# Second-layer edge and self weights moved into PSUM bank 5, with hidden-row transposes confined to bank 4

A Trainium2 kernel in raw Bass, reviewed for correctness before it was run.

## The reference

~~~python
import numpy as np
import jax
import jax.numpy as jnp
def _softmax(x, axis=-1):
    return jax.nn.softmax(x, axis=axis)
def _gelu(x):
    return jax.nn.gelu(x, approximate=True)
def _silu(x):
    return jax.nn.silu(x)
def _sigmoid(x):
    return jax.nn.sigmoid(x)
def _layernorm(x, axis=-1, eps=1e-05):
    m = jnp.mean(x, axis=axis, keepdims=True)
    v = jnp.var(x, axis=axis, keepdims=True)
    return (x - m) / jnp.sqrt(v + eps)
def _scatter_add(tgt, idx, src, axis=0):
    return tgt.at[idx].add(src)
def _segment_sum(src, seg, n):
    return jax.ops.segment_sum(src, seg, n)
kernel_name = 'mk_adj_resnorm_d2_adj_r2_380c8d'
def setup_inputs(seed: int=0):
    np.random.seed(seed)
    _w = jnp.asarray
    def _rec_inputs():
        import jax
        import jax.numpy as jnp
        _gk = jax.random.key(seed)
        x = -0.0004776 + 1.001 * jax.random.normal(jax.random.fold_in(_gk, 1), (2048, 512), jnp.float32)
        _a = jax.random.bernoulli(jax.random.fold_in(_gk, 2), 0.00195312, (2048, 2048))
        _a = jnp.logical_or(_a, jnp.eye(2048, dtype=bool))
        _af = _a.astype(jnp.float32)
        adj = _af
        return (x, adj)
    x, adj = _rec_inputs()
    def _L0_gnn_setup():
        import jax, jax.numpy as jnp
        import numpy as np
        N, H, E, HEADS = (1500, 512, 10000, 8)
        DK = H // HEADS
        key = jax.random.key(seed)
        k1, k2, k3, k4 = jax.random.split(key, 4)
        inst_feature = jax.random.normal(k1, (N, H), dtype=jnp.float32)
        rel_pair_index = jax.random.randint(k2, (E, 2), 0, N, dtype=jnp.int64)
        agg = jnp.zeros((N, N), dtype=jnp.float32)
        agg = agg.at[rel_pair_index[:, 0], rel_pair_index[:, 1]].set(1.0)
        agg = agg.at[jnp.arange(N), jnp.arange(N)].set(1.0)
        std = float(np.sqrt(2.0 / (H + DK)))
        Wq = jax.random.normal(k3, (H, H), dtype=jnp.float32) * std
        Wk = jax.random.normal(k4, (H, H), dtype=jnp.float32) * std
        bq = jnp.zeros((H,), dtype=jnp.float32)
        bk = jnp.zeros((H,), dtype=jnp.float32)
        return {'inst_feature': inst_feature, 'aggregator_matrix': agg, 'rel_pair_index': rel_pair_index, 'Wq': Wq, 'bq': bq, 'Wk': Wk, 'bk': bk}
    _L0_gnn_all = _L0_gnn_setup()
    _L0_gnn_in = {k: v for k, v in _L0_gnn_all.items() if k in ('rel_pair_index', 'Wq', 'bq', 'Wk', 'bk')}
    del _L0_gnn_all
    def _L1_gnn_setup():
        import jax, jax.numpy as jnp
        import numpy as np
        N = 2048
        D_IN = 512
        H = 16
        DH = D_IN // H
        ALPHA = 0.2
        MASK_VAL = -65500.0
        key = jax.random.key(seed)
        ks = jax.random.split(key, 7)
        x = jax.random.normal(ks[0], (N, D_IN), dtype=jnp.float32)
        adj = jax.random.randint(ks[1], (N, N), 0, 2).astype(jnp.float32)
        s = 1.0 / np.sqrt(D_IN)
        W_seq = jax.random.normal(ks[2], (D_IN, D_IN), dtype=jnp.float32) * s
        a1 = jax.random.normal(ks[3], (DH,), dtype=jnp.float32) / np.sqrt(DH)
        a2 = jax.random.normal(ks[4], (DH,), dtype=jnp.float32) / np.sqrt(DH)
        W_out = jax.random.normal(ks[5], (D_IN, D_IN), dtype=jnp.float32) * s
        b_out = jax.random.normal(ks[6], (D_IN,), dtype=jnp.float32) * 0.01
        return {'x': x, 'adj': adj, 'W_seq': W_seq, 'a1': a1, 'a2': a2, 'W_out': W_out, 'b_out': b_out}
    _L1_gnn_all = _L1_gnn_setup()
    _L1_gnn_in = {k: v for k, v in _L1_gnn_all.items() if k in ('W_seq', 'a1', 'a2', 'W_out', 'b_out')}
    del _L1_gnn_all
    return {'x': x, 'adj': adj, 'L0_gnn_rel_pair_index': _L0_gnn_in['rel_pair_index'], 'L0_gnn_Wq': _L0_gnn_in['Wq'], 'L0_gnn_bq': _L0_gnn_in['bq'], 'L0_gnn_Wk': _L0_gnn_in['Wk'], 'L0_gnn_bk': _L0_gnn_in['bk'], 'L1_gnn_W_seq': _L1_gnn_in['W_seq'], 'L1_gnn_a1': _L1_gnn_in['a1'], 'L1_gnn_a2': _L1_gnn_in['a2'], 'L1_gnn_W_out': _L1_gnn_in['W_out'], 'L1_gnn_b_out': _L1_gnn_in['b_out']}
def reference(x, adj, L0_gnn_rel_pair_index, L0_gnn_Wq, L0_gnn_bq, L0_gnn_Wk, L0_gnn_bk, L1_gnn_W_seq, L1_gnn_a1, L1_gnn_a2, L1_gnn_W_out, L1_gnn_b_out):
    import jax
    import jax.numpy as jnp
    def _L0_gnn_ref(inst_feature, aggregator_matrix, rel_pair_index, Wq, bq, Wk, bk):
        import jax, jax.numpy as jnp
        import numpy as np
        N, H, E, HEADS = (1500, 512, 10000, 8)
        DK = H // HEADS
        n = inst_feature.shape[0]
        sub = rel_pair_index[:, 0]
        obj = rel_pair_index[:, 1]
        q = (inst_feature[sub] @ Wq.T + bq).reshape(-1, HEADS, DK)
        k = (inst_feature[obj] @ Wk.T + bk).reshape(-1, HEADS, DK)
        att = ((q * k).sum(-1) / np.sqrt(DK)).T.astype(inst_feature.dtype)
        scores = jnp.zeros((HEADS, n, n), dtype=inst_feature.dtype)
        scores = scores.at[:, sub, obj].set(att)
        mask = (1.0 - aggregator_matrix).astype(bool)
        scores = jnp.where(mask[None], -jnp.inf, scores)
        di = jnp.arange(n)
        scores = scores.at[:, di, di].set(1e-07)
        attn = jax.nn.softmax(scores, axis=2)
        aggregator_factor = attn.sum(axis=0) / HEADS
        return aggregator_factor @ inst_feature
    def _L1_gnn_ref(x, adj, W_seq, a1, a2, W_out, b_out):
        import jax, jax.numpy as jnp
        import numpy as np
        N = 2048
        D_IN = 512
        H = 16
        DH = D_IN // H
        ALPHA = 0.2
        MASK_VAL = -65500.0
        seq = (x @ W_seq).reshape(N, H, DH)
        score1 = jnp.einsum('nhd,d->hn', seq, a1)
        score2 = jnp.einsum('nhd,d->hn', seq, a2)
        scores = score1[:, :, None] + score2[:, None, :]
        scores = jax.nn.leaky_relu(scores, negative_slope=ALPHA)
        scores = scores + (1.0 - adj)[None, :, :] * MASK_VAL
        attn = jax.nn.softmax(scores, axis=-1)
        hidden = jnp.einsum('hij,jhd->ihd', attn, seq).reshape(N, D_IN)
        hidden = hidden @ W_out + b_out
        return jax.nn.elu(hidden)
    x = _layernorm(x + _L0_gnn_ref(x, adj, L0_gnn_rel_pair_index, L0_gnn_Wq, L0_gnn_bq, L0_gnn_Wk, L0_gnn_bk), axis=-1)
    x = _layernorm(x + _L1_gnn_ref(x, adj, L1_gnn_W_seq, L1_gnn_a1, L1_gnn_a2, L1_gnn_W_out, L1_gnn_b_out), axis=-1)
    return x
_drawn_inputs = setup_inputs
def setup_inputs(seed=0):
    import zlib
    import numpy as np
    out = dict(_drawn_inputs(seed))
    spreads = {'L0_gnn_bq': (0.0, 2.0), 'L0_gnn_bk': (0.0, 2.0)}
    factors = {'L0_gnn_Wq': 54.134, 'L0_gnn_Wk': 74.306, 'L1_gnn_b_out': 7.141}
    for name, (base, spread) in spreads.items():
        noise = np.random.default_rng([zlib.crc32(name.encode()), seed]).standard_normal(out[name].shape)
        drawn = base * np.exp(spread * noise) if base else spread * noise
        out[name] = jnp.asarray(drawn.astype(out[name].dtype))
    for name, factor in factors.items():
        out[name] = (out[name] * factor).astype(out[name].dtype)
    return out
~~~

## The kernel before

This version passed the check below.

Parts that the change does not touch are left out, as marked.

~~~python
from contextlib import ExitStack
import numpy as np
import concourse.bass as bass
from concourse import mybir
ALU = mybir.AluOpType
ACT = mybir.ActivationFunctionType
X = mybir.AxisListType.X
F32 = mybir.dt.float32
F16 = mybir.dt.float16
BF16 = mybir.dt.bfloat16
I32 = mybir.dt.int32
P = 128
class Stage:
    def __init__(self, sem, steps):
        self.sem, self.n, self.at = sem, len(steps), {s: i for i, s in enumerate(steps)}
    def after(self, turn, step):
        return turn * self.n + (self.at[step] + 1)
def two_layer_graph_attention(nc, x, adj, pairs, Wq, bq, Wk, bk, W_seq, a1, a2, W_out, b_out, out):
    N, D = x.shape
    E = pairs.shape[0]
    NB = N // P
    KT = D // P
    H0, H1 = 8, 16
    D0, D1 = D // H0, D // H1
    HW = D1 + 1
    ROW = H1 * HW
    HALF = ROW // 2
    SLOPE, EPS, SELF = 0.2, 1e-5, 1e-7
    LONE = float(np.exp(-SELF))
    TC = E // P
    TAIL = E - TC * P
    T = TC + 1
    CH = 8
    KE = 4
    GE = KE + 1
    GR = 3
    KW = 18 + 32
    FEW = 3
    FAR = 5.0e6
    NONE = 1.0e9
    FEWER = P // 2
    LAST = NB - 4
    SENT = 11
    AGAIN = ((0, 4), (4, 6), (6, 10), (10, 16))
    assert N * N < FAR < 2 ** 23
    with ExitStack() as ctx:
        def sb(name, shape, dt=F32):
            return ctx.enter_context(nc.sbuf_tensor(name, shape, dt))
        def sem(name):
            return ctx.enter_context(nc.semaphore(name))
# ... lines 51 to 123 left out
        ps = ctx.enter_context(nc.psum_tensor("ps", [P, 8, 512], F32))
# ... lines 125 to 128 left out
        WT = part(arenaA, 0, [2, KT, D])
# ... lines 130 to 170 left out
        owner = nc.dram_tensor("owner", (N * N, 1), F32).ap()
        mtab = nc.dram_tensor("mtab", (N, H0), F32).ap()
        wtab = nc.dram_tensor("wtab", (N, 9), F32).ap()
        seqtab = nc.dram_tensor("seqtab", (N, ROW), F32).ap()
        etab = nc.dram_tensor("etab", (2, H1, N), F32).ap()
# ... lines 176 to 212 left out
        NCH = -(-T // CH)
# ... lines 214 to 235 left out
                      + ["rd", "hid", "end"])
        L_pe = Stage(sem("L_pe"), [f"j{j}" for j in range(NB)])
        c_eb = sem("c_eb")
        cnt_made, cnt_summed, bad_made, bad_summed, flag_made = (
            sem(n) for n in ("cnt_made", "cnt_summed", "bad_made", "bad_summed", "flag_made"))
        span_made, keys_spread, keys_saved, edges_made = (
            sem(n) for n in ("span_made", "keys_spread", "keys_saved", "edges_made"))
        tab_store, e_arg, e_exp, e_mul, e_agg, e_rec, e_hid = (
            sem(n) for n in ("tab_store", "e_arg", "e_exp", "e_mul", "e_agg", "e_rec", "e_hid"))
        e_gather = [sem(f"e_gather{k}") for k in range(GR)]
        sp_arg = sem("sp_arg")
        e_first = [sem("e_first0"), sem("e_first1")]
        s1_split, mxe_made = sem("s1_split"), sem("mxe_made")
        self_arg, self_made, self_exp, self_kept = (sem(n) for n in ("self_arg", "self_made", "self_exp", "self_kept"))
        own_laid, e_own, hot_made, late_link = (sem(n) for n in ("own_laid", "e_own", "hot_made", "late_link"))
        e_link = sem("e_link")
        opened = sem("opened")
        e_cap, stat, z_sum = sem("e_cap"), sem("stat"), sem("z_sum")
        def every_tile(eng, body, count):
            with eng.Fori(0, T) as u:
                with eng.If(u * P < count):
                    body(u)
        def misfits(eng):
            eng.wait_ge(flag_made, 1)
            return eng.value_load(badi[0:1, 0:1], min_val=0, max_val=4 * P)
        def how_many(eng):
            eng.wait_ge(nv_made, 1)
            return eng.value_load(nvali[0:1, 0:1], min_val=0, max_val=T * P)
        def parts_of(b):
            return ((0, FEW), (FEW, GE)) if b == 0 else ((0, GE),)
        def lots_of(b):
            return tuple((k, k + 1) for k in range(GE)) if b == 0 else ((0, 2), (2, GE))
        def weighed(b, k):
            before_b = sum(len(lots_of(a)) for a in range(b))
            return before_b + 1 + [lo <= k < hi for lo, hi in lots_of(b)].index(True)
        def bank(n, width=512):
            return ps[:, n, 0:width]
        RB = ps[:, 5:8, :].rearrange("p a b -> p (a b)")[:, 0:10 * P].rearrange("p (r e) -> p r e", r=10)
        R0 = ps[:, 6:8, :].rearrange("p a (r e) -> p (a r) e", e=P)
        NW = 2 * KT
        def x_again(b):
            return x_soon[:, b, :] if b < 4 else x_late[:, b, :]
        def turn_banks(b):
            k = 2 * (b % 2)
            return ps[:, k:k + 2, :].rearrange("p a c -> p (a c)").bitcast(F16).rearrange("p (j i) -> p j i", j=NB)
        def last_half(c):
            return bank((7, 0)[c])[:, c * D // 2:(c + 1) * D // 2]
        def half_bank(n):
            return ps[:, (2, 3, 6)[n % 3], 0:D // 2 + H1]
        def sent(b):
            return 16 * ((b - SENT) // 2 + 1)
        rows_of = part(arenaA, 0, [NB, ROW])
        seq = part(arenaA, 0, [NB, H1, HW])
        hid = rows_of[:, :, 0:D]
        x1 = ax
        HC = D // 2 + H1
# ... lines 292 to 315 left out
        G = part(spare, 6144, [GR, GE * H1, HW])
# ... lines 317 to 321 left out
        s2 = seq[:, :, :, D1]
        gm = sb("gm", [P, 3, H1])
        M2 = sb("M2", [P, H1])
        EF = part(arenaB, 3 * N + NB * (D1 + 1), [4, NB, H1])
        Fh = part(arenaB, 7696, [2, NB])
        rden = part(arenaB, 7728, [2, 8])
        z = part(scores, NB * 2 * H1, [2, NB, H1])
        Wo = part(spare, 0, [KT, D])
        hT = part(spare, 2048, [2, KT, P])
        zt = part(spare, 3072, [2, D])
        ze = part(spare, 4096, [2, D])
        zt2 = part(spare, 5120, [2, D])
        bo_at = 6144 + GR * GE * ROW
        bo = part(spare, bo_at, [D])
        sa = part(arenaB, 2 * NB * GE * H1, [4, NB, H1])
        selfp = part(arenaB, 2 * NB * GE * H1 + 4 * NB * H1, [NB, H1])
        block = ctx.enter_context(nc.Block())
        @block.sync
        def _(sp):
            def load_row(b):
                if b >= 2:
                    sp.wait_ge(row_cast, b - 1)
                sp.dma_start(arow[:, b % 2, :], adj[b * P:(b + 1) * P, :]).then_inc(c_row[b % 2], 16)
            def load_x(q):
                sp.dma_start(x_in[:, 4 * q:4 * q + 4, :],
                             x[4 * q * P:4 * (q + 1) * P, :].rearrange("(b p) d -> p b d", p=P)).then_inc(c_x[q], 16)
            sp.wait_ge(cleared, 1)
            sp.dma_start(pr[:, 0:TC, :], pairs[0:TC * P, :].rearrange("(p t) c -> p t c", p=P)).then_inc(c_pr, 16)
            sp.dma_start(pr[0:TAIL, TC, :], pairs[TC * P:E, :]).then_inc(c_pr, 16)
            load_row(0)
            load_x(0)
# ... lines 353 to 364 left out
            sp.dma_start(Wse, W_seq.rearrange("(b p) d -> p b d", p=P)).then_inc(c_we, 16)
            sp.dma_start(a12[:, 0, :], a1.rearrange("(o d) -> o d", o=1).to_broadcast([P, D1])).then_inc(c_a12, 16)
            sp.dma_start(a12[:, 1, :], a2.rearrange("(o d) -> o d", o=1).to_broadcast([P, D1])).then_inc(c_a12, 16)
            def send_row(b):
                sp.wait_ge(row_cast, b + 1)
# ... lines 370 to 390 left out
            for q, (lo, hi) in enumerate(AGAIN[1:]):
                sp.dma_start(x_late[:, lo:hi, :],
                             x[lo * P:hi * P, :].rearrange("(b p) d -> p b d", p=P)).then_inc(again[q + 1], 16)
            count = how_many(sp)
            with sp.If(FEWER < count):
# ... lines 396 to 439 left out
        def _(pool):
            g = nc.gpsimd
            g.memset(ident[:], 0.0).then_inc(masks, 1)
            g.memset(ones[:], 1.0).then_inc(masks, 1)
            g.memset(bias[:, 0:1], SELF).then_inc(masks, 1)
# ... lines 445 to 458 left out
            pool.wait_ge(masks, 10)
            g.tensor_copy(identh[:], ident[:]).then_inc(masks, 1)
            pool.wait_ge(idx_made, 1)
            for t in range(T):
# ... lines 463 to 524 left out
            with pool.If(misfit < 1):
                pool.wait_ge(tab_store, 16 * NB)
                for b in range(NB):
                    if b % 4 == 0:
                        pool.wait_ge(edges_made, b // 4 + 1)
                    if b >= GR:
                        pool.wait_ge(e_agg, b - GR + 1)
                    for k in range(GE):
                        landed = e_first[k // FEW] if b == 0 else e_gather[b % GR]
# ... lines 534 to 538 left out
        def _(pe):
            t = nc.tensor
            pe.wait_ge(masks, 11)
            def turn_rows(b):
# ... lines 543 to 545 left out
                for j in range(NB):
                    ins = t.transpose(turn_banks(b)[:, j, :], arowh[:, b % 2, j * P:(j + 1) * P], identh[:])
                    if j % 8 == 7:
                        ins.then_inc(row_turned, 1)
            def multiply(b, lo, hi):
                if lo == 0 and b < SENT:
                    pe.wait_ge(row_evac, 2 * (b + 1))
# ... lines 553 to 597 left out
            def pair_rows():
# ... lines 599 to 604 left out
                pe.wait_ge(ue_made, 1)
                t.transpose(ps[:, 1, 0:P], Ue[:], ident[:]).then_inc(rows_made, 1)
            def pair_sums():
                pe.wait_ge(u_saved, 1)
# ... lines 609 to 623 left out
            Q = NB // 4
# ... lines 625 to 653 left out
            def loop_a(u):
                D_, M_, S_ = A_dve, A_pe, A_act
# ... lines 656 to 719 left out
                        pe.wait_ge(s12_saved, n - 2)
                    for k in range(KT):
                        ins = t.matmul(half_bank(n), xT[:, b % 2, k, :], Wx[:, k, s, :], start=(k == 0),
                                       stop=(k == KT - 1))
                    ins.then_inc(seq_made, 1)
            def spread_keys(b):
                pe.wait_ge(span_made, b + 1)
                pe.wait_ge(s1_split, b + 1)
                if b >= 1:
                    pe.wait_ge(keys_saved, b)
                for k in range(KE):
                    ins = t.matmul(ps[:, 7, k * KW:(k + 1) * KW], span[:, b % 2, k * P:(k + 1) * P], ek[:, b, :],
                                   start=True, stop=True, skip_group_check=True)
                ins.then_inc(keys_spread, 1)
            def turn_hidden(b):
                if b >= 2:
                    pe.wait_ge(h_evac, b - 1)
                for k in range(KT):
                    ins = t.transpose(bank(4 + b % 2)[:, k * P:(k + 1) * P], hid[:, b, k * P:(k + 1) * P], ident[:])
                ins.then_inc(h_turned, 1)
            def project(b):
                if b == 0:
                    pe.wait_ge(o_load, 32)
                pe.wait_ge(bias_laid, b + 1)
                pe.wait_ge(h_evac, b + 1)
                for k in range(KT):
                    ins = t.matmul(bank(6 + b % 2), hT[:, b % 2, k, :], Wo[:, k, :], start=False, stop=(k == KT - 1),
                                   skip_group_check=True)
                ins.then_inc(z_made, 1)
            def project_half(c):
                b = NB - 1
                pe.wait_ge(bias_laid, NB + c)
                pe.wait_ge(h_evac, NB)
                for k in range(KT):
                    ins = t.matmul(last_half(c), hT[:, b % 2, k, :], Wo[:, k, c * D // 2:(c + 1) * D // 2], start=False,
# ... lines 755 to 778 left out
            def pe_first_norm():
# ... lines 780 to 797 left out
                pe.wait_ge(g_part, 1)
                t.transpose(ps[0:H1, 6, 0:P], gm[:, 0, :], ident[:]).then_inc(g_turned, 1)
                pe.wait_ge(g_diag, 1)
                pe.wait_ge(keys_saved, NB)
# ... lines 802 to 805 left out
            def pe_second_layer():
                misfit = misfits(pe)
                with pe.If(misfit < 1):
                    for b in range(NB):
                        if b == 1:
                            open_bank(6)
                            open_bank(7)
                        if b >= 2:
                            pe.wait_ge(e_hid, b - 1)
                            turn_hidden(b - 2)
                        if b >= 3:
                            project(b - 3)
                        pe.wait_ge(e_own, b + 1)
                        pe.wait_ge(hot_made, b + 1)
                        for k in range(1, GE):
                            pe.wait_ge(e_mul, weighed(b, k))
                            for c in range(2):
                                ins = t.matmul(bank(2 * (b % 2) + c, HALF), ehot[:, b % 2, k - 1, :],
                                               Grow[:, b % GR, k, c * HALF:(c + 1) * HALF],
                                               start=False, stop=(k == GE - 1), skip_group_check=True)
                        ins.then_inc(e_agg, 1)
                    pe.wait_ge(e_hid, NB - 1)
                    turn_hidden(NB - 2)
                    project(NB - 3)
                    pe.wait_ge(e_hid, NB)
                    turn_hidden(NB - 1)
                    project(NB - 2)
                    for c in range(2):
                        project_half(c)
                with pe.If(0 < misfit):
                    pe_dense()
                    pe.wait_ge(L_dve.sem, L_dve.n * H1)
# ... lines 838 to 857 left out
        def _(act):
# ... lines 859 to 869 left out
            def high(b):
                s.copy(xsplit[:, 0, b, :], x_in[:, b, :]).then_inc(high_done, 1)
            def save_turned(b):
                for k in range(2):
                    act.wait_ge(row_turned, 2 * b + k + 1)
                    s.copy(adjT[:, b, 8 * k:8 * k + 8, :], turn_banks(b)[:, 8 * k:8 * k + 8, :]).then_inc(row_evac, 1)
            def save_ax(b):
                act.wait_ge(ax_made, b + 1)
                s.copy(ax[:, b, :], bank(4 + b % 2)).then_inc(ax_saved, 1)
            cast_row(0)
            for q in range(4):
# ... lines 881 to 889 left out
            def block_step(b):
                if b + 1 < NB:
                    cast_row(b + 1)
                if b == 15:
                    act.wait_ge(rows_made, 1)
                    s.copy(Up[:], ps[:, 1, 0:P]).then_inc(u_saved, 1)
                if b < SENT:
                    save_turned(b)
                save_ax(b - 2)
                if b == 3:
                    for g in range(NW):
                        act.wait_ge(w_turned, g + 1)
                        s.copy(WT[:, g // KT, g % KT, :], bank(6 + g % 2)).then_inc(w_evac_a, 1)
                if b == 13:
                    act.wait_ge(so_turned, 1)
                    for w in range(2):
                        s.copy(xsoT[:, w].rearrange("p k e -> p (k e)"), bank(6 + w)).then_inc(so_evac, 1)
            def last_rows():
                for b in (NB - 2, NB - 1):
                    block_step(b)
                act.wait_ge(pair_step.sem, pair_step.after(0, "mx8"))
                s.activation(pe8[:, 3, :], pe8[:, 2, :], ACT.Exp).then_inc(ex8_made, 1)
                s.activation(pe8[:, 4, :], pe8[:, 0, :], ACT.Exp, scale=-1.0).then_inc(ex8_made, 1)
                s.activation(pe8[:, 5, :], pe8[:, 0, :], ACT.Exp, scale=-1.0, bias=bias[:, 0:1]).then_inc(ex8_made, 1)
                s.activation(gate[:, 4:5], bias[:, 1:2], ACT.Sqrt)
                save_ax(NB - 2)
            for b in range(2, NB - 2):
                block_step(b)
            def loop_a(u):
                act.wait_ge(A_pe.sem, A_pe.after(u, "turn"))
                for w in range(2):
                    s.copy(xsoT[:, w].rearrange("p k e -> p (k e)"), bank(1 + w)).then_inc(A_act.sem, 1)
                act.wait_ge(A_pe.sem, A_pe.after(u, "qk"))
                s.copy(ksbm, bank(4)).then_inc(A_act.sem, 1)
            def loop_b(u):
                act.wait_ge(B_dve.sem, B_dve.after(u, "cap"))
                s.activation(attv[:, 1, :], attv[:, 0, :], ACT.Exp).then_inc(B_act.sem, 1)
            def act_many_pairs(count):
                save_ax(NB - 1)
# ... lines 929 to 931 left out
                act.wait_ge(mx_made, 1)
                s.activation(rt[:, 1], rt[:, 0], ACT.Exp, scale=-1.0).then_inc(e_made, 1)
                s.activation(rt[:, 2], rt[:, 0], ACT.Exp, scale=-1.0, bias=bias[:, 0:1]).then_inc(e_made, 1)
                act.wait_ge(slow_wload, 16 * (KT + 1))
            def scale_x(b):
# ... lines 937 to 941 left out
                s.activation(bank(4 + b % 2), x_again(b), ACT.Identity,
                             scale=selfw[:, 1, b:b + 1]).then_inc(scaled, 1)
            def root(b):
                act.wait_ge(var_made, b + 1)
                s.activation(rstd[:, 0, b:b + 1], mv[:, b, 1:2], ACT.Sqrt, bias=bias[:, 1:2]).then_inc(root_made, 1)
            def save_xT(b):
                act.wait_ge(x_turned, b + 1)
                if b >= 2:
                    act.wait_ge(seq_made, 2 * b - 2)
                s.copy(xT[:, b % 2].rearrange("p k e -> p (k e)"), bank(b % 2)).then_inc(x_evac, 1)
            def save_seq(b):
                for k in range(2):
                    n = 2 * b + k
                    act.wait_ge(seq_made, n + 1)
                    s.copy(seq[:, b, 8 * k:8 * k + 8, 0:D1],
                           half_bank(n)[:, 0:D // 2].rearrange("p (h d) -> p h d", h=8)).then_inc(seq_saved, 1)
                    s.copy((s1, s2)[k][:, b, :], half_bank(n)[:, D // 2:D // 2 + H1]).then_inc(s12_saved, 1)
            def save_keys(b):
                act.wait_ge(keys_spread, b + 1)
                if b == 0:
                    act.wait_ge(summed, 4)
                if b % 4 == 0 and b >= 8:
                    act.wait_ge(edges_made, b // 4 - 1)
                s.copy(kbuf[:, b % 8].rearrange("p k c -> p (k c)"), ps[:, 7, 0:KE * KW]).then_inc(keys_saved, 1)
            def copy_turned(b):
                act.wait_ge(h_turned, b + 1)
                if b >= 2:
                    act.wait_ge(z_made, b - 1)
                s.copy(hT[:, b % 2].rearrange("p k e -> p (k e)"), bank(4 + b % 2)).then_inc(h_evac, 1)
            def lay_bias(b):
                if b == 0:
                    act.wait_ge(o_load, 32)
                    act.wait_ge(opened, 6)
                if b >= 2:
                    act.wait_ge(z_sum, b - 1)
                s.copy(bank(6 + b % 2), bo).then_inc(bias_laid, 1)
            def elu_part(b, measured=0):
                act.wait_ge(z_made, b + 1)
                if b >= 2:
                    act.wait_ge(z_used, b - 1)
                if measured > 0:
                    act.wait_ge(stat, 4 * measured)
                s.activation(zt[:, b % 2, :], bank(6 + b % 2), ACT.Relu, scale=-1.0).then_inc(z_neg, 1)
                act.wait_ge(z_neg, b + 1)
                s.activation(ze[:, b % 2, :], zt[:, b % 2, :], ACT.Exp, scale=-1.0).then_inc(z_exp, 1)
            def lay_half(c):
                if c == 0:
                    act.wait_ge(z_sum, NB - 2)
                else:
                    act.wait_ge(e_hid, NB - 1)
                s.copy(last_half(c), bo[:, c * D // 2:(c + 1) * D // 2]).then_inc(bias_laid, 1)
            def elu_half(c):
                b, cols = NB - 1, slice(c * D // 2, (c + 1) * D // 2)
                act.wait_ge(z_made, NB + c)
                act.wait_ge(z_used, b - 1)
                s.activation(zt[:, b % 2, cols], last_half(c), ACT.Relu, scale=-1.0).then_inc(z_neg, 1)
                act.wait_ge(z_neg, NB + c)
                s.activation(ze[:, b % 2, cols], zt[:, b % 2, cols], ACT.Exp, scale=-1.0).then_inc(z_exp, 1)
            def spread_of(b):
                act.wait_ge(z_used, b + 1)
                s.activation(zt[:, b % 2, :], x1[:, b, :], ACT.Identity, accum_out=stats[:, b, 0:1]).then_inc(stat, 1)
                act.wait_ge(stat, 4 * b + 1)
                s.activation(mv[:, b, 0:1], stats[:, b, 0:1], ACT.Identity, scale=-1.0 / D).then_inc(stat, 1)
                s.activation(stats[:, b, 1:2], stats[:, b, 0:1], ACT.Identity, scale=-float(D) ** -1.5).then_inc(stat, 1)
                act.wait_ge(stat, 4 * b + 3)
                s.activation(zt[:, b % 2, :], x1[:, b, :], ACT.Square, bias=stats[:, b, 1:2], scale=float(D) ** -0.5,
                             accum_out=mv[:, b, 1:2]).then_inc(stat, 1)
            def last_roots(lo, hi, k):
                s.activation(rstd[:, 0, lo:hi], mv[:, lo:hi, 1], ACT.Ln, bias=bias[:, 1:2]).then_inc(log_made, 1)
                act.wait_ge(log_made, k + 1)
                s.activation(rstd[:, 1, lo:hi], rstd[:, 0, lo:hi], ACT.Exp, scale=-0.5).then_inc(last_root, 1)
            def norm_of(b):
                act.wait_ge(last_root, b // 2 + 1)
                s.activation(stats[:, b, 2:3], mv[:, b, 0:1], ACT.Identity, scale=rstd[:, 1, b:b + 1]).then_inc(shift_made, 1)
                act.wait_ge(shift_made, b + 1)
                s.activation(x1[:, b, :], x1[:, b, :], ACT.Identity, bias=stats[:, b, 2:3],
                             scale=rstd[:, 1, b:b + 1]).then_inc(fin_a, 1)
            def act_first_norm(last_waits):
                act.wait_ge(fast_done if last_waits else pairs_ready, 1)
# ... lines 1021 to 1044 left out
            def act_second_layer():
                misfit = misfits(act)
                with act.If(misfit < 1):
                    s.preload_act_table_set("natural_log_exp_and_others")
                    act.wait_ge(self_made, 1)
                    s.activation(sa[:, 2], sa[:, 1], ACT.Exp).then_inc(self_exp, 1)
                    for b in range(NB):
                        for lo, hi in parts_of(b):
                            n = b + 1 + (b > 0 or lo > 0)
                            a0, a2 = (earg[:, i, lo * H1:hi * H1] for i in (0, 2))
                            act.wait_ge(e_arg, n)
                            if n >= 2:
                                act.wait_ge(e_exp, n - 1)
                            s.activation(a2, a0, ACT.Relu, scale=-1.0).then_inc(e_cap, 1)
                            act.wait_ge(e_cap, n)
                            s.activation(G[:, b % GR, lo * H1:hi * H1, D1], a2, ACT.Exp, scale=-1.0).then_inc(e_exp, 1)
                        if b >= 2:
                            copy_turned(b - 2)
                        if b >= 4:
                            elu_part(b - 4, b - 5)
                        if b >= 5:
                            spread_of(b - 5)
                        if b >= 2:
                            lay_bias(b - 2)
                        if b >= 6 and b % 2 == 0:
                            act.wait_ge(stat, 4 * (b - 4))
                            last_roots(b - 6, b - 4, b // 2 - 3)
                        if b >= 7:
                            norm_of(b - 7)
                    elu_part(LAST, LAST - 1)
                    spread_of(LAST - 1)
# ... lines 1076 to 1097 left out
                with act.If(0 < misfit):
                    act.wait_ge(args_made, 1)
                    for k in range(2):
                        s.activation(EF[:, k], z[:, k], ACT.Exp).then_inc(exps_made, 1)
                    act.wait_ge(args_made, 2)
                    s.activation(EF[:, 2], z[:, 0], ACT.Exp).then_inc(exps_made, 1)
                    s.activation(EF[:, 3], z[:, 0], ACT.Exp, scale=SLOPE).then_inc(exps_made, 1)
                    for k in range(2):
                        act.wait_ge(s1_turned, k + 1)
                        s.copy(eT[0:H1, k, :], ps[0:H1, 0:4, :].rearrange("p a b -> p (a b)")).then_inc(s1_saved, 1)
                    for b in range(NB):
                        lay_bias(b)
# ... lines 1110 to 1124 left out
        def _(dve):
            v = nc.vector
            links, sp_args = [0], [0]
            SEG = N // 8
# ... lines 1129 to 1204 left out
            def attend():
# ... lines 1206 to 1217 left out
                v.tensor_tensor(diag, ident[:].unsqueeze(1).to_broadcast([P, 10, P]),
                                rowsrc[:].unsqueeze(2).to_broadcast([P, 10, P]), ALU.mult).then_inc(pair_step.sem, 1)
            def weigh_pairs():
                dve.wait_ge(rows_made, 1)
# ... lines 1222 to 1246 left out
            def share_pairs():
# ... lines 1248 to 1260 left out
                v.tensor_tensor(vsel[:], lead3[:].unsqueeze(2).to_broadcast([P, 3, NB]),
                                bsel[:].unsqueeze(1).to_broadcast([P, 3, NB]), ALU.mult).then_inc(pair_step.sem, 1)
                link(v.tensor_tensor(tmp[:, 10:11], tmp[:, 8:9], curS[:, H0:H0 + 1], ALU.mult))
                link(v.tensor_tensor(tmp[:, 11:12], tmp[:, 7:8], tmp[:, 10:11], ALU.subtract))
# ... lines 1265 to 1336 left out
            def loop_a(u):
                S = A_dve
# ... lines 1339 to 1409 left out
            def loop_put(u):
                S = O1_dve
# ... lines 1412 to 1414 left out
                dve.wait_ge(a_scatter, 16 * (u + 1))
                dve.wait_ge(O1_pool.sem, O1_pool.after(u, "first"))
                dve.wait_ge(S.sem, S.after(u, "cidx"))
                v.memset(wv[:, 3:4], 0.0).then_inc(S.sem, 1)
            def loop_get(u):
                S = O2_dve
# ... lines 1421 to 1426 left out
                own("blank")
                dve.wait_ge(O2_pool.sem, O2_pool.after(u, "first"))
                dve.wait_ge(b_own, 16 * (u + 1))
                v.scalar_tensor_tensor(cur[:, 10:11], winner[:], cur[:, 11:12], cur[:, 10:11], ALU.is_equal,
# ... lines 1431 to 1435 left out
            def loop_b(u):
                S = B_dve
# ... lines 1438 to 1444 left out
                dve.wait_ge(b_m, 16 * (u + 1))
                dve.wait_ge(B_pool.sem, B_pool.after(u, "first"))
                v.tensor_scalar_max(mg[:], mg[:], SELF).then_inc(S.sem, 1)
                own("mx")
# ... lines 1449 to 1461 left out
            def loop_c(u):
                S = C_dve
# ... lines 1464 to 1470 left out
                dve.wait_ge(c_gather, 32 * (u + 1))
                dve.wait_ge(C_pool.sem, C_pool.after(u, "first"))
                v.tensor_tensor(attv[:, 0, :], curS[:, 0:H0], tg[:, 0:H0], ALU.mult).then_inc(S.sem, 1)
                own("sp")
# ... lines 1475 to 1626 left out
            link(v.tensor_reduce(gm[0:H1, 2, 0:1], ps[0:H1, 6, 0:P], X, ALU.max))
            v.tensor_scalar(gm[0:H1, 1, :], ident[0:H1, 0:H1], gm[0:H1, 2, 0:1], None, ALU.mult).then_inc(g_diag, 1)
            v.tensor_tensor(sa[:, 0], s1, s2, ALU.add).then_inc(self_arg, 1)
            dve.wait_ge(self_arg, 1)
# ... lines 1631 to 1638 left out
            def sums(b):
                k = 2 * (b % 2)
                return ps[:, k:k + 2, 0:HALF].rearrange("p c (h e) -> p c h e", h=8)
            def heads(rows):
                return rows.rearrange("p (c h) e -> p c h e", c=2)
            def own_share(b):
                dve.wait_ge(self_kept, 1)
                dve.wait_ge(opened, 4)
                if b >= 2:
                    dve.wait_ge(e_hid, b - 1)
                v.tensor_tensor(sums(b), heads(seq[:, b]),
                                heads(selfp[:, b].unsqueeze(2)).to_broadcast([P, 2, 8, HW]), ALU.mult).then_inc(own_laid, 1)
            def add_nearest(b):
                dve.wait_ge(own_laid, b + 1)
                dve.wait_ge(e_mul, weighed(b, 0))
                v.tensor_tensor(sums(b), sums(b), heads(G[:, b % GR, 0:H1]), ALU.add).then_inc(e_own, 1)
            def finish(b):
                dve.wait_ge(e_agg, b + 1)
                v.reciprocal(sden[:, b % 2].rearrange("p (c h) -> p c h", c=2), sums(b)[:, :, :, D1]).then_inc(e_rec, 1)
                dve.wait_ge(e_rec, b + 1)
                v.tensor_tensor(heads(hid[:, b, :].rearrange("p (h d) -> p h d", h=H1)), sums(b)[:, :, :, 0:D1],
                                heads(sden[:, b % 2].unsqueeze(2)).to_broadcast([P, 2, 8, D1]), ALU.mult).then_inc(e_hid, 1)
            def self_args():
                v.tensor_tensor(sa[:, 1], s1, mB, ALU.add).then_inc(self_arg, 1)
                dve.wait_ge(self_arg, 3)
                v.scalar_tensor_tensor(sa[:, 3], sa[:, 1], SLOPE, sa[:, 1], ALU.mult, ALU.max).then_inc(self_arg, 1)
                dve.wait_ge(self_arg, 4)
                v.tensor_tensor(sa[:, 0], sa[:, 2], sa[:, 3], ALU.subtract).then_inc(self_arg, 1)
                v.tensor_tensor(mxe[:, :, 0:H1], sa[:, 3], lacks[:].unsqueeze(2).to_broadcast([P, NB, H1]),
                                ALU.add).then_inc(mxe_made, 1)
                dve.wait_ge(self_arg, 5)
                v.tensor_scalar_min(sa[:, 1], sa[:, 0], 0.0).then_inc(self_made, 1)
            def largest(c):
                rows = "p b (k h) -> p b k h"
                some = mxe[:, 4 * c:4 * c + 4, H1:].rearrange(rows, k=KE)
                v.tensor_tensor(some, s1e[:, 4 * c:4 * c + 4, H1:].rearrange(rows, k=KE),
                                M2[:].unsqueeze(1).unsqueeze(1).to_broadcast([P, 4, KE, H1]), ALU.add).then_inc(mxe_made, 1)
                dve.wait_ge(mxe_made, 2 * c + 3)
                v.scalar_tensor_tensor(some, some, SLOPE, some, ALU.mult, ALU.max).then_inc(mxe_made, 1)
            def arguments(b, lo, hi):
                first, most = (w[:, b, lo * H1:hi * H1] for w in (s1e, mxe))
                a0, a1_ = (earg[:, n, lo * H1:hi * H1] for n in range(2))
                v.tensor_tensor(a0, first, G[:, b % GR, lo * H1:hi * H1, D1], ALU.add).then_inc(sp_arg, 1)
                sp_args[0] += 1
                dve.wait_ge(sp_arg, sp_args[0])
# ... lines 1684 to 1694 left out
            def sparse():
# ... lines 1696 to 1702 left out
                dve.wait_ge(seq_made, 2 * NB)
                dve.wait_ge(x_evac, NB)
                dve.wait_ge(tab_store, 16 * NB)
                late(v.memset(seq[:, :, :, D1:HW], 1.0))
                def one_hots(b):
                    v.tensor_tensor(ehot[:, b % 2], iota[:, 0:P].unsqueeze(1).to_broadcast([P, KE, P]),
                                    erow[:, b * KE:(b + 1) * KE].unsqueeze(2).to_broadcast([P, KE, P]),
                                    ALU.is_equal).then_inc(hot_made, 1)
                def weigh(b, lo, hi):
                    dve.wait_ge(e_exp, b + 1 + (b > 0 or lo > 0))
                    for first, last in lots_of(b):
                        if not lo <= first < hi:
                            continue
                        some = G[:, b % GR, first * H1:last * H1]
                        v.tensor_tensor(some[:, :, 0:D1], some[:, :, 0:D1],
                                        some[:, :, D1:HW].to_broadcast([P, (last - first) * H1, D1]),
                                        ALU.mult).then_inc(e_mul, 1)
                        if first == 0:
                            add_nearest(b)
                own_share(0)
                one_hots(0)
                for lo, hi in parts_of(0):
                    dve.wait_ge(e_first[lo // FEW], 16 * (hi - lo))
                    arguments(0, lo, hi)
                    weigh(0, lo, hi)
                for b in range(1, NB):
                    if b == 1:
                        own_share(1)
                        one_hots(1)
                    dve.wait_ge(e_gather[b % GR], 16 * GE * (b // GR + (b % GR > 0)))
                    arguments(b, 0, GE)
                    if b >= 2:
# ... lines 1735 to 1755 left out
            def dense():
                ties = [0]
                def tie(ins):
                    ties[0] += 1
                    ins.then_inc(e_link, 1)
                    dve.wait_ge(e_link, ties[0])
                tie(v.tensor_tensor(EF[:, 0], s1, mB, ALU.add))
                tie(v.scalar_tensor_tensor(EF[:, 1], EF[:, 0], SLOPE, EF[:, 0], ALU.mult, ALU.max))
# ... lines 1764 to 1772 left out
                with dve.Fori(0, H1) as h:
                    L = L_dve
                    def own(step):
                        dve.wait_ge(L.sem, L.after(h, step))
                    v.tensor_scalar_mul(seqh[:, :, 0:D1], rows_of[:, :, bass.ds(h * HW, D1)], 1.0).then_inc(L.sem, 1)
                    v.tensor_scalar_mul(Fh.unsqueeze(3), EF[:, 2:4, :, bass.ds(h, 1)], 1.0).then_inc(L.sem, 1)
                    own("Fh")
                    dve.wait_ge(c_eb, 32 * (h + 1))
# ... lines 1781 to 1793 left out
                    O = ps[:, 0:2, 0:8 * (D1 + 1)].rearrange("p a (b d) -> p a b d", b=8)
                    v.reciprocal(rden.unsqueeze(3), O[:, :, :, D1:D1 + 1]).then_inc(L.sem, 1)
                    own("rd")
                    for a in range(2):
# ... lines 1798 to 1814 left out
_INS = ['x', 'adj', 'L0_gnn_rel_pair_index', 'L0_gnn_Wq', 'L0_gnn_bq', 'L0_gnn_Wk', 'L0_gnn_bk', 'L1_gnn_W_seq',
        'L1_gnn_a1', 'L1_gnn_a2', 'L1_gnn_W_out', 'L1_gnn_b_out']
_OUTS = [((2048, 512), 'float32')]
def kernel(**inputs):
# ... lines 1819 to 1824 left out
    for name in _INS:
        a = _np.ascontiguousarray(inputs[name])
        arrays[f"in_{name}_dram"] = a
        args.append(nc.dram_tensor(f"in_{name}_dram", a.shape, _mybir.dt.from_np(a.dtype), kind="ExternalInput").ap())
    for i, (shape, dtype) in enumerate(_OUTS):
        dt = _mybir.dt.from_np(_np.dtype(dtype))
        args.append(nc.dram_tensor(f"out_{i}_dram", shape, dt, kind="ExternalOutput").ap())
# ... lines 1832 to 1836 left out
~~~

## The change

The sparse second layer multiplies gathered rows by softmax weights on VectorE, with both operands in SBUF, while GpSimd is preparing gathers. The change places one operand of the weighting multiply (`wps`) and of the self-share multiply (`selfp`) in PSUM, so each reads only one tensor from SBUF. ScalarE writes each exponential twice: first to `wps` for the multiply, then into column `D1` of `G` for the denominators, counted by a new semaphore `e_col`. Bank 5 is freed by sending every hidden-row transpose through bank 4.

~~~diff
--- before.py
+++ after.py
@@ -247,9 +247,9 @@
         e_first = [sem("e_first0"), sem("e_first1")]
         s1_split, mxe_made = sem("s1_split"), sem("mxe_made")
         self_arg, self_made, self_exp, self_kept = (sem(n) for n in ("self_arg", "self_made", "self_exp", "self_kept"))
         own_laid, e_own, hot_made, late_link = (sem(n) for n in ("own_laid", "e_own", "hot_made", "late_link"))
-        e_link = sem("e_link")
+        e_link, e_col = sem("e_link"), sem("e_col")
         opened = sem("opened")
         e_cap, stat, z_sum = sem("e_cap"), sem("stat"), sem("z_sum")
         def every_tile(eng, body, count):
             with eng.Fori(0, T) as u:
@@ -272,8 +272,10 @@
             return ps[:, n, 0:width]
         RB = ps[:, 5:8, :].rearrange("p a b -> p (a b)")[:, 0:10 * P].rearrange("p (r e) -> p r e", r=10)
         R0 = ps[:, 6:8, :].rearrange("p a (r e) -> p (a r) e", e=P)
         NW = 2 * KT
+        wps = ps[:, 5, 0:GR * GE * H1].rearrange("p (r w) -> p r w", r=GR)
+        selfp = ps[:, 5, GR * GE * H1:GR * GE * H1 + NB * H1].rearrange("p (b h) -> p b h", b=NB)
         def x_again(b):
             return x_soon[:, b, :] if b < 4 else x_late[:, b, :]
         def turn_banks(b):
             k = 2 * (b % 2)
@@ -333,9 +335,8 @@
         zt2 = part(spare, 5120, [2, D])
         bo_at = 6144 + GR * GE * ROW
         bo = part(spare, bo_at, [D])
         sa = part(arenaB, 2 * NB * GE * H1, [4, NB, H1])
-        selfp = part(arenaB, 2 * NB * GE * H1 + 4 * NB * H1, [NB, H1])
         block = ctx.enter_context(nc.Block())
         @block.sync
         def _(sp):
             def load_row(b):
@@ -731,12 +732,12 @@
                     ins = t.matmul(ps[:, 7, k * KW:(k + 1) * KW], span[:, b % 2, k * P:(k + 1) * P], ek[:, b, :],
                                    start=True, stop=True, skip_group_check=True)
                 ins.then_inc(keys_spread, 1)
             def turn_hidden(b):
-                if b >= 2:
-                    pe.wait_ge(h_evac, b - 1)
+                if b >= 1:
+                    pe.wait_ge(h_evac, b)
                 for k in range(KT):
-                    ins = t.transpose(bank(4 + b % 2)[:, k * P:(k + 1) * P], hid[:, b, k * P:(k + 1) * P], ident[:])
+                    ins = t.transpose(bank(4)[:, k * P:(k + 1) * P], hid[:, b, k * P:(k + 1) * P], ident[:])
                 ins.then_inc(h_turned, 1)
             def project(b):
                 if b == 0:
                     pe.wait_ge(o_load, 32)
@@ -818,8 +819,9 @@
                         pe.wait_ge(e_own, b + 1)
                         pe.wait_ge(hot_made, b + 1)
                         for k in range(1, GE):
                             pe.wait_ge(e_mul, weighed(b, k))
+                            pe.wait_ge(e_col, b + 1 + (b > 0 or k >= FEW))
                             for c in range(2):
                                 ins = t.matmul(bank(2 * (b % 2) + c, HALF), ehot[:, b % 2, k - 1, :],
                                                Grow[:, b % GR, k, c * HALF:(c + 1) * HALF],
                                                start=False, stop=(k == GE - 1), skip_group_check=True)
@@ -966,9 +968,9 @@
             def copy_turned(b):
                 act.wait_ge(h_turned, b + 1)
                 if b >= 2:
                     act.wait_ge(z_made, b - 1)
-                s.copy(hT[:, b % 2].rearrange("p k e -> p (k e)"), bank(4 + b % 2)).then_inc(h_evac, 1)
+                s.copy(hT[:, b % 2].rearrange("p k e -> p (k e)"), bank(4)).then_inc(h_evac, 1)
             def lay_bias(b):
                 if b == 0:
                     act.wait_ge(o_load, 32)
                     act.wait_ge(opened, 6)
@@ -1056,9 +1058,10 @@
                             if n >= 2:
                                 act.wait_ge(e_exp, n - 1)
                             s.activation(a2, a0, ACT.Relu, scale=-1.0).then_inc(e_cap, 1)
                             act.wait_ge(e_cap, n)
-                            s.activation(G[:, b % GR, lo * H1:hi * H1, D1], a2, ACT.Exp, scale=-1.0).then_inc(e_exp, 1)
+                            s.activation(wps[:, b % GR, lo * H1:hi * H1], a2, ACT.Exp, scale=-1.0).then_inc(e_exp, 1)
+                            s.activation(G[:, b % GR, lo * H1:hi * H1, D1], a2, ACT.Exp, scale=-1.0).then_inc(e_col, 1)
                         if b >= 2:
                             copy_turned(b - 2)
                         if b >= 4:
                             elu_part(b - 4, b - 5)
@@ -1650,8 +1653,9 @@
                                 heads(selfp[:, b].unsqueeze(2)).to_broadcast([P, 2, 8, HW]), ALU.mult).then_inc(own_laid, 1)
             def add_nearest(b):
                 dve.wait_ge(own_laid, b + 1)
                 dve.wait_ge(e_mul, weighed(b, 0))
+                dve.wait_ge(e_col, b + 1 + (b > 0))
                 v.tensor_tensor(sums(b), sums(b), heads(G[:, b % GR, 0:H1]), ALU.add).then_inc(e_own, 1)
             def finish(b):
                 dve.wait_ge(e_agg, b + 1)
                 v.reciprocal(sden[:, b % 2].rearrange("p (c h) -> p c h", c=2), sums(b)[:, :, :, D1]).then_inc(e_rec, 1)
@@ -1714,10 +1718,10 @@
                         if not lo <= first < hi:
                             continue
                         some = G[:, b % GR, first * H1:last * H1]
                         v.tensor_tensor(some[:, :, 0:D1], some[:, :, 0:D1],
-                                        some[:, :, D1:HW].to_broadcast([P, (last - first) * H1, D1]),
-                                        ALU.mult).then_inc(e_mul, 1)
+                                        wps[:, b % GR, first * H1:last * H1].unsqueeze(2).to_broadcast(
+                                            [P, (last - first) * H1, D1]), ALU.mult).then_inc(e_mul, 1)
                         if first == 0:
                             add_nearest(b)
                 own_share(0)
                 one_hots(0)
~~~

## The check

The check is the build for the chip, then a run in the instruction-level simulator with its race detector on. The run must end, and the outputs must be finite and agree with the reference within bounds. The ways it can end:

A. it passes
B. a data race: two accesses to the same memory (SBUF, PSUM or DRAM) that nothing orders, a PSUM bank conflict among them
C. a semaphore race: a wait that different increments can meet, or an increment or clear that is not ordered with a wait and can change what the wait sees
D. deadlock or hang: instructions wait on each other for ever, whether the build finds the cycle, the simulator stops, or the run times out
E. NaN or inf turns up in an output or on the way
F. wrong values: finite, but they differ from the reference by more than the check allows
G. a read of memory that was never written or still holds another tile's data, or an access out of bounds
H. the build refuses the kernel: no space, an operand or instruction that the hardware rules do not allow, or a check of the builder such as low-precision accumulation
I. the chip stops the program with an error

## The review, before the run

**Space and shapes.** `wps` takes 3·5·16 = 240 fp32 columns and `selfp` 16·16 = 256. Together they take 496 of 512, all in bank 5, with no overlap. The broadcast of `wps` matches `some[:, :, 0:D1]`. Each changed VectorE multiply has one PSUM input and one SBUF input, and all writes are fp32. The line that writes `selfp` is not shown. VectorE is the likely writer; GpSimd would be refused.

**`e_col` counts.** ScalarE increments it once per part: twice for b=0, once for each later block, 17 in all.
- PE waits for `b + 1 + (b > 0 or k >= FEW)`: 1 for b=0, k=1..2; 2 for b=0, k=3..4; b+2 afterwards. This matches.
- `add_nearest` waits for 1 at b=0 and b+2 later. This covers its k=0 column.
- Refilling a `G` slot waits on `e_agg`. That follows PE's `e_col` waits and `e_own`, so the late column write has finished.

**Single bank 4.** `turn_hidden(b)` waits for `h_evac >= b`, so `copy_turned(b-1)` has drained the bank.
- In PE trip b, `turn_hidden(b-2)` needs `h_evac >= b-2`. The following `project(b-3)` already needed the same value.
- ScalarE reaches that copy in its trip b-1 and needs only earlier PE work. No cycle appears.
- At the tail, `turn_hidden(15)` needs `copy_turned(14)`, which depends on `h_turned` 15 and `z_made` 13. Both come earlier in PE order.

**`wps` reuse.** Trip b writes slot `b % 3` after `e_arg`. VectorE issues that after the preceding `weigh`, so the exact bytes are protected.

**Scratch `a2`.** The second Exp also reads `a2`, but the next Relu still waits only for `act.wait_ge(e_exp, n - 1)`. For b≥2, `add_nearest(b-1)` waits for `e_col`, and the next `e_arg` follows it. For n=3 (b=1), `add_nearest(0)` waited only for `e_col` 1. The second Exp of part 2 reads columns 48..79, which Relu 3 overwrites, and no semaphore orders them. ScalarE's FIFO probably makes this harmless, but other same-engine reuses are guarded, such as `own_share` waiting for `e_hid`.

**Bank 5 as a shared bank (least trust).** Disjoint columns are not enough. The Trainium skill's PSUM page says two different engines on one bank and 32-partition quadrant collide even at different addresses, and names ScalarE with VectorE explicitly. Both tenants of bank 5 span all 128 partitions.
- For b≥2, `arguments(b, 0, GE)` releases ScalarE to run the Exp into `wps[:, b % GR, ...]`.
- `own_share(b)` reads `selfp[:, b]` from the same bank. It must follow `finish(b-2)` because it waits for `e_hid` b-1, and must precede `weigh(b)` because `add_nearest` waits for `own_laid` b+1.
- The visible `if b >= 2:` directly after `arguments` is the natural place for `finish`, `own_share` and `one_hots`. VectorE would then read bank 5 while ScalarE may be writing it.
- The waits in `own_share` are `self_kept`, `opened` and `e_hid`. None mentions `e_exp`, and ScalarE's Exp waits for nothing after `arguments(b)`.

First expected pair: the b=2 Exp writes bank-5 columns 160..239 while `own_share(2)` reads columns 272..287. Before the change both lived in SBUF, so no bank rule applied. Elsewhere, `last_half` puts two half-width outputs in banks 7 and 0.

`own_share(0)` and `own_share(1)` are safe: the first precedes any Exp, and the second follows the `e_exp` 2 wait.

**Numerics.** Both Exps read the same `a2`, so weights and denominators agree. `own_share` and `add_nearest` keep their arithmetic.

The main doubts are whether the detector works by bank for ScalarE against VectorE, and the order in the omitted lines.

A 0.27, B 0.62, C 0.01, D 0.02, E 0.01, F 0.02, G 0.01, H 0.03, I 0.01

Forecast: B

## The result

The version failed with a data race.

~~~text
RaceCondition: Single-core race (core 0)
WRITE(stage) without proper synchronization with prior op READ(stage) which is Activation instruction #220, but this WRITE is only synchronized with Activation instructions through #219.
Prior Instruction I-6473 : ACT Activation out=[dt.float32@adjT_set+7760:[[16384, 128], [33, 32]]] in=[dt.float32@stage_set+1232:[[4096, 128], [1, 32]], 0, -1, 0] func=ActivationFunctionType.Exp  update:S[e_col]++1
Current Instruction I-6476 : ACT Activation wait:S[e_exp]>=2 out=[dt.float32@stage_set+1184:[[4096, 128], [1, 80]]] in=[dt.float32@stage_set+1024:[[4096, 128], [1, 80]], 0, -1, 0] func=ActivationFunctionType.Relu  update:S[e_cap]++1
~~~

## The repair

A later version passed the same check. Against the failing version:

~~~diff
--- before.py
+++ after.py
@@ -268,19 +268,18 @@
         def weighed(b, k):
             before_b = sum(len(lots_of(a)) for a in range(b))
             return before_b + 1 + [lo <= k < hi for lo, hi in lots_of(b)].index(True)
         def bank(n, width=512):
             return ps[:, n, 0:width]
         RB = ps[:, 5:8, :].rearrange("p a b -> p (a b)")[:, 0:10 * P].rearrange("p (r e) -> p r e", r=10)
         R0 = ps[:, 6:8, :].rearrange("p a (r e) -> p (a r) e", e=P)
         NW = 2 * KT
         wps = ps[:, 5, 0:GR * GE * H1].rearrange("p (r w) -> p r w", r=GR)
-        selfp = ps[:, 5, GR * GE * H1:GR * GE * H1 + NB * H1].rearrange("p (b h) -> p b h", b=NB)
         def x_again(b):
             return x_soon[:, b, :] if b < 4 else x_late[:, b, :]
         def turn_banks(b):
             k = 2 * (b % 2)
             return ps[:, k:k + 2, :].rearrange("p a c -> p (a c)").bitcast(F16).rearrange("p (j i) -> p j i", j=NB)
         def last_half(c):
             return bank((7, 0)[c])[:, c * D // 2:(c + 1) * D // 2]
         def half_bank(n):
             return ps[:, (2, 3, 6)[n % 3], 0:D // 2 + H1]
@@ -330,18 +329,19 @@
         z = part(scores, NB * 2 * H1, [2, NB, H1])
         Wo = part(spare, 0, [KT, D])
         hT = part(spare, 2048, [2, KT, P])
         zt = part(spare, 3072, [2, D])
         ze = part(spare, 4096, [2, D])
         zt2 = part(spare, 5120, [2, D])
         bo_at = 6144 + GR * GE * ROW
         bo = part(spare, bo_at, [D])
         sa = part(arenaB, 2 * NB * GE * H1, [4, NB, H1])
+        selfp = part(arenaB, 2 * NB * GE * H1 + 4 * NB * H1, [NB, H1])
         block = ctx.enter_context(nc.Block())
         @block.sync
         def _(sp):
             def load_row(b):
                 if b >= 2:
                     sp.wait_ge(row_cast, b - 1)
                 sp.dma_start(arow[:, b % 2, :], adj[b * P:(b + 1) * P, :]).then_inc(c_row[b % 2], 16)
             def load_x(q):
                 sp.dma_start(x_in[:, 4 * q:4 * q + 4, :],
@@ -1050,19 +1050,19 @@
                     s.preload_act_table_set("natural_log_exp_and_others")
                     act.wait_ge(self_made, 1)
                     s.activation(sa[:, 2], sa[:, 1], ACT.Exp).then_inc(self_exp, 1)
                     for b in range(NB):
                         for lo, hi in parts_of(b):
                             n = b + 1 + (b > 0 or lo > 0)
                             a0, a2 = (earg[:, i, lo * H1:hi * H1] for i in (0, 2))
                             act.wait_ge(e_arg, n)
                             if n >= 2:
-                                act.wait_ge(e_exp, n - 1)
+                                act.wait_ge(e_col, n - 1)
                             s.activation(a2, a0, ACT.Relu, scale=-1.0).then_inc(e_cap, 1)
                             act.wait_ge(e_cap, n)
                             s.activation(wps[:, b % GR, lo * H1:hi * H1], a2, ACT.Exp, scale=-1.0).then_inc(e_exp, 1)
                             s.activation(G[:, b % GR, lo * H1:hi * H1, D1], a2, ACT.Exp, scale=-1.0).then_inc(e_col, 1)
                         if b >= 2:
                             copy_turned(b - 2)
                         if b >= 4:
                             elu_part(b - 4, b - 5)
                         if b >= 5:
~~~

## Which parts matter

Each of these was run through the same check:

- only the part of the repair at lines 339 to 339 (from `block = ctx.enter_context(nc.Block())`) of the failing version: failed with a data race, as before
- only the part of the repair at lines 1059 to 1059 (from `act.wait_ge(e_exp, n - 1)`) of the failing version: failed with a data race ("PsumBankConflict: PSUM bank conflict (core 0): Activation WRITE(ps) and the earlier DVE READ(ps) both use PSUM bank 5, partitions 0-31, and nothing orders them: the earlier instruction is DVE instruction #596 and engine Activation is only synchronized with DVE instructions through #595. Two engines may not access one 2048-byte PSUM bank within the same 32-partition quadrant at the same time, reads included and whether or not their bytes overlap (here partitions 0-127 on DVE and 0-127 on Activation): the bank is one single-ported RAM per partition and the")
- the repair without its part at lines 277 to 277 (from `selfp = ps[:, 5, GR * GE * H1:GR * GE * H1 + NB * H1].rearrange("p (b `) of the failing version: passed the check
- the repair without its part at lines 1059 to 1059 (from `act.wait_ge(e_exp, n - 1)`) of the failing version: failed with a data race, as before

## Why

**The failing pair.** The change gives the scratch `a2` a second reader but leaves the guard on its reuse at the first.

Each part now runs three ScalarE steps on `a2`:
- the Relu writes it and increments `e_cap`;
- `s.activation(wps[:, b % GR, lo * H1:hi * H1], a2, ACT.Exp, scale=-1.0).then_inc(e_exp, 1)` reads it;
- `s.activation(G[:, b % GR, lo * H1:hi * H1, D1], a2, ACT.Exp, scale=-1.0).then_inc(e_col, 1)` reads it again.

The next Relu still waits only for `act.wait_ge(e_exp, n - 1)`. Before the change the sole Exp carried `e_exp`, so that wait covered every reader. Now it stops one instruction short.

**The numbers.**
- The prior instruction reads 32 elements at `stage_set+1232` and writes 32 elements with step 33. 32 is (5 − 3)·16, the second part of b=0.
- The current Relu writes 80 elements at `stage_set+1184`, which is a whole block, and carries `wait:S[e_exp]>=2`. So n − 1 = 2, n = 3 and b = 1.
- 1232 − 1184 = 48, so the earlier Exp still reads columns 48..79 of the range the Relu overwrites.
- `e_exp` 2 comes from the `wps` Exp, which is #219. The reader is the next instruction, #220, counted on `e_col`.

**Why this trip.** At n=2 the same gap is harmless. The Relu writes columns 48..79 while the second Exp of part one reads 0..47.

At n=3 no other path supplies the order. `e_arg` comes from VectorE, whose one visible `e_col` wait before `arguments(1, 0, GE)` is in `add_nearest(0)`, for the value 1. PE waits for 2, but the tool found no path from there to this Relu. From b=2 on, `add_nearest(b-1)` waits for `e_col` b+1 = n − 1, so later blocks are covered if `weigh(b-1)` precedes `arguments(b)`. That call is in omitted lines.

**A second fault behind it.** With only line 1059 repaired, the check fails with `PsumBankConflict`: an Activation write and an earlier DVE read in bank 5, ACT being synchronized through #595 and the read being #596. `selfp` and `wps` lie in one bank, and disjoint columns do not separate two engines.

**The repair.**
- Line 1059, `act.wait_ge(e_col, n - 1)`, cures the first race. `e_col` is raised by the last reader of `a2`, so the Relu waits for it to complete. The repair without it fails as before.
- Line 339 puts `selfp` back in `arenaB`, in SBUF. Alone it fails as before. Line 1059 alone shows the bank conflict, and the two together pass, so it is needed. It removes the shared use of the bank rather than adding a wait.
- Deleting the PSUM `selfp` at line 277 is inert, because the repair without it passes. The name is rebound at line 339 before the engine blocks use it.

`wps` stays in bank 5 in the passing version, so the check accepts the weighting multiply's new operand there. The single bank 4 and the `e_col` waits on PE and in `add_nearest` are also unchanged.

**Not settled.** The conflict message, as printed, names no address. That read #596 is the `selfp` operand of `own_share` is inferred from moving `selfp` curing it and from `own_share` being its one visible reader; the trip is not shown. Whether a wait could have kept `selfp` in bank 5 was not run.

## On a chip

For the reported `a2` race nothing shown establishes harm: both instructions run on ScalarE, whose queue is strict FIFO, and the stale reads measured in the skill pages are reads after writes, not this overwrite after a read. The bank-5 conflict would do harm if the two accesses overlapped in time: the Trainium skill's PSUM page reports a collision error, status 1004 and wrong data in colliding reads when ScalarE and VectorE use one bank and quadrant together.

## The review in hindsight

The letter was right, but the pair forecast to fail first was not the one that did.

The review worked out the reported pair exactly: "The second Exp of part 2 reads columns 48..79, which Relu 3 overwrites, and no semaphore orders them." It then set the pair aside with "ScalarE's FIFO probably makes this harmless". That assumed the detector accepts program order on one engine.

The code already argued against this. The old line `act.wait_ge(e_exp, n - 1)` is a ScalarE wait on ScalarE's own Exp, there to protect this scratch. `act.wait_ge(e_cap, n)` is likewise a same-engine wait. The review noticed that other same-engine reuses are guarded and still ranked this one below bank 5.

The step that decided its forecast, that "Disjoint columns are not enough" in bank 5, was also a real fault. The run with only line 1059 repaired reports it, hidden until then behind the earlier race.

## What to carry to other kernels

When a change adds a second reader of a scratch buffer, make the guard on its next write cover every reader; here both readers run in order on one engine, and waiting for the later one's semaphore cured the race. This detector requires it even when both instructions are activations on ScalarE's queue, as here. Count the wait trip by trip: a path through another engine can cover most trips and miss one, as at n=3 here. When operands move from SBUF to PSUM, order every pair of engines by bank and quadrant, reads included, because disjoint columns give no protection.
